# A change to a kernel

A Trainium2 kernel in Tile for eight cores. Each change is traced through the code before it is run; then its result is given, and at the end why.

## The inputs

From the reference program:

~~~python
kernel_name = 'mk_decoder_postln_d1_seqx_r4_31ab53'
~~~

The reference program's inputs, by name, type and shape, before any split over the cores:

~~~text
x: bfloat16 [4, 512, 512]
ctx_2048: bfloat16 [4, 512, 512]
L0_attn_ln_g: bfloat16 [512]
L0_attn_ln_b: bfloat16 [512]
L0_attn_Wq: bfloat16 [512, 512]
L0_attn_bq: bfloat16 [512]
L0_attn_Wk: bfloat16 [512, 512]
L0_attn_bk: bfloat16 [512]
L0_attn_Wv: bfloat16 [512, 512]
L0_attn_bv: bfloat16 [512]
L0_attn_Wo: bfloat16 [512, 512]
L0_attn_bo: bfloat16 [512]
L0_ffn_router_weight: bfloat16 [512, 64]
L0_ffn_gate_proj: bfloat16 [64, 512, 192]
L0_ffn_up_proj: bfloat16 [64, 512, 192]
L0_ffn_down_proj: bfloat16 [64, 192, 512]
~~~

## The kernel

This version passes the check below. Parts that the changes do not touch are left out, as marked.

~~~python
import numpy as np
import concourse.bass as bass
import concourse.tile as tile
from concourse import mybir
BF = mybir.dt.bfloat16
F16 = mybir.dt.float16
F32 = mybir.dt.float32
I32 = mybir.dt.int32
U32 = mybir.dt.uint32
ALU = mybir.AluOpType
AF = mybir.ActivationFunctionType
AX = mybir.AxisListType.X
GROUPS = [list(range(8))]
NEG = -1.0e9
SCALE = 1.0 / float(np.sqrt(32.0))
def input_shard_spec():
    b = ("core_a", "core_b")
    e = ("core_a", "core_b", "hbm")
    return {
        "x": (b, None, None),
        "ctx_2048": (b, None, None),
        "L0_ffn_gate_proj": (e, None, None),
        "L0_ffn_up_proj": (e, None, None),
        "L0_ffn_down_proj": (e, None, None),
    }
def _consts():
# ... lines 27 to 32 left out
    iotas = np.tile(np.repeat(np.arange(16.0), 8), 16)[None, :].repeat(128, 0)
# ... lines 34 to 44 left out
    trash = np.tile(2049.0 + p[:, None] + 128.0 * np.arange(2)[None, :], (1, 8))
    return cb.astype(np.float32), ch.astype(np.float32), trash.astype(np.float32)
def kernel(tc, ins, outs):
    nc = tc.nc
# ... lines 49 to 54 left out
    for c in range(8):
        aux[c, 1, :, 0:128] = NEG if c % 2 == 0 else 0.0
        aux[c, 2, :, 128:256] = 0.0 if c % 2 == 0 else NEG
    import ml_dtypes
    cb_d = nc.inline_tensor(cb_np, name="cst_b")
# ... lines 60 to 63 left out
    with contextlib.ExitStack() as es:
        W = es.enter_context(tc.sbuf_pool(name="w", bufs=1))
        wk = es.enter_context(tc.sbuf_pool(name="wk", bufs=2))
        es_at = contextlib.ExitStack()
        AT = es_at.enter_context(tc.sbuf_pool(name="at", bufs=1))
        ps = es.enter_context(tc.psum_pool(name="ps", bufs=1))
        def pa(name, shape=(128, 512), dt=F32):
            return ps.tile(list(shape), dt, tag="a", bufs=3, name=name)
        def pb(name):
            return ps.tile([128, 1024], F32, tag="b", bufs=2, name=name)
        om = ps.tile([128, 512], F32, tag="o", bufs=1, name="om")
        EV = mybir.EngineType
        es_m = contextlib.ExitStack()
# ... lines 77 to 79 left out
        wu = W.tile([128, 512], BF, name="wu")
        nc.vector.memset(wu[:], 0.0)
        half = W.tile([128, 4], F32, name="half")
# ... lines 83 to 87 left out
        xk = AT.tile([128, 4, 512], BF, name="xk")
        for i in range(4):
            xd = nc.sync.dma_start(out=xk[:, i, :], in_=ins["x"][0, bass.ds(blk[i], 128), :])
        id32 = W.tile([128, 128], F32, name="id32")
        nc.scalar.dma_start(out=id32[:], in_=cb_d[:, 0:128])
        gb = W.tile([128, 2, 4], BF, name="gb")
        nc.scalar.dma_start(out=gb[:, 0, :], in_=ins["L0_attn_ln_g"][:].rearrange("(p k) -> p k", k=4))
        nc.scalar.dma_start(out=gb[:, 1, :], in_=ins["L0_attn_ln_b"][:].rearrange("(p k) -> p k", k=4))
        def wload(name, eng, pat="(p k) n -> p k n"):
            t = AT.tile([128, 4, 512], BF, tag=name, name=name)
            kw = {"k": 4} if "(p k)" in pat else {"m": 4}
            eng.dma_start(out=t[:], in_=ins[name][:, :].rearrange(pat, **kw))
            return t
        st1 = AT.tile([128, 16, 768], BF, name="st1")
        st2 = AT.tile([128, 16, 768], BF, name="st2")
# ... lines 103 to 105 left out
        cb = W.tile([128, 512], BF, name="cb")
# ... lines 107 to 111 left out
        brow = AT.tile([12, 128], BF, name="brow")
        for i, n in enumerate(("bq", "bk", "bv")):
            nc.sync.dma_start(out=brow[4 * i:4 * i + 4, :], in_=ins["L0_attn_" + n][:].rearrange("(m p) -> m p", m=4))
        ctx = AT.tile([128, 4, 512], BF, name="ctx")
# ... lines 116 to 118 left out
        gbf = W.tile([128, 2, 4], F32, name="gbf")
        vh = AT.tile([128, 4, 16, 33], BF, name="vh")
        vl = AT.tile([128, 4, 16, 33], BF, name="vl")
        v2 = AT.tile([128, 4, 16, 33], BF, name="v2")
        pg = nc.dram_tensor("pg", [2304, 512], BF)
        xg = nc.dram_tensor("xg", [2048, 512], BF)
        def warm(n):
            for _ in range(n):
                nc.tensor.matmul(om[:, 392:512], wu[:, 0:128], wu[:, 0:120], start=True, stop=True)
        def ln_rs(mv):
            rs = wk.tile([128, 1], F32, tag="rs", bufs=8, name="rs")
            nc.gpsimd.tensor_scalar_add(rs[:], mv[:, 1:2], 1e-5)
            nc.gpsimd.tensor_tensor(rs[:], rs[:], half[:, 0:1], ALU.pow)
            return rs
        def ln_stats(y):
            st = wk.tile([128, 6], F32, tag="st", bufs=4, name="st")
            nc.vector.bn_stats(st[:], y)
            mv = wk.tile([128, 2], F32, tag="mv", bufs=8, name="mv")
            nc.vector.bn_aggr(mv[:], st[:])
            return mv, ln_rs(mv)
        def ln_apply(dst, y, mv, rs):
            nc.vector.tensor_scalar(dst, y, mv[:, 0:1], rs[:, 0:1], ALU.subtract, ALU.mult)
        warm(70)
        xn = AT.tile([128, 4, 512], F32, tag="A", name="xn")
        mv4 = wk.tile([128, 4, 2], F32, bufs=1, name="mv4")
        rs4 = wk.tile([128, 4], F32, bufs=1, name="rs4")
        nb4 = wk.tile([128, 4], F32, bufs=1, name="nb4")
        def stats4(i):
            st = wk.tile([128, 6], F32, tag="st", bufs=4, name="st")
            nc.vector.bn_stats(st[:], xk[:, i, :])
            nc.vector.bn_aggr(mv4[:, i, :], st[:])
        def rs_nb(i, n):
            r = rs4[:, i:i + n]
            nc.gpsimd.tensor_scalar_add(r, mv4[:, i:i + n, 1], 1e-5)
            nc.gpsimd.tensor_tensor(r, r, half[:, 0:n], ALU.pow)
        def nb_xn(i, n):
            nc.vector.scalar_tensor_tensor(nb4[:, i:i + n], mv4[:, i:i + n, 0], -1.0, rs4[:, i:i + n], ALU.mult, ALU.mult)
            for j in range(i, i + n):
                nc.scalar.activation(out=xn[:, j, :], in_=xk[:, j, :], func=AF.Identity, scale=rs4[:, j:j + 1], bias=nb4[:, j:j + 1])
# ... lines 158 to 168 left out
        xh = AT.tile([128, 4, 512], BF, tag="B", name="xh")
        xl = AT.tile([128, 4, 512], BF, tag="C", name="xl")
        for k in range(4):
# ... lines 172 to 176 left out
            if k:
                warm(2)
            nc.scalar.activation(out=xh[:, k, :], in_=tp[:], func=AF.Identity, scale=gbf[:, 0, k:k + 1])
            nc.vector.scalar_tensor_tensor(xl[:, k, :], tp[:], gbf[:, 0, k:k + 1], xh[:, k, :], ALU.mult, ALU.subtract)
        bps = pa("bps", [128, 12], BF)
        nc.tensor.transpose(bps[:], brow[:], ident[0:12, 0:12])
        bcol = W.tile([128, 12], F32, name="bcol")
        nc.vector.tensor_copy(bcol[:], bps[:])
        cbp = om[:, 0:12]
        def bias(i, w_):
            for m in range(4):
                for k in range(4):
                    nc.tensor.matmul(cbp[:, 4 * i + m:4 * i + m + 1], w_[:, k, 128 * m:128 * (m + 1)], gb[:, 1, k:k + 1], start=(k == 0), stop=(k == 3))
        bias(0, wq)
        bias(1, wkk)
        nc.vector.tensor_tensor(bcol[:, 0:8], bcol[:, 0:8], cbp[:, 0:8], ALU.add)
        wo = wload("L0_attn_Wo", nc.scalar, "(m p) n -> p m n")
        borow = AT.tile([1, 512], BF, name="borow")
        nc.scalar.dma_start(out=borow[:], in_=ins["L0_attn_bo"][:].rearrange("(o n) -> o n", o=1))
        wr = W.tile([128, 4, 64], BF, name="wr")
# ... lines 197 to 203 left out
        dn = [AT.tile([128, 4, 768], BF, tag=f"D{i}", name=f"dn{i}") for i in range(3)]
        def own(t, k):
            return t[:, k, :].rearrange("p (a o t) -> p a o t", a=2, o=2)[:, :, 0, :]
        st1v = st1[:].rearrange("p (m r) t -> p m r t", r=4)
        for mp in range(2):
            ms = slice(2 * mp, 2 * mp + 2)
            for m in (2 * mp, 2 * mp + 1):
                kp = pb("kp")
                cols = slice(128 * m, 128 * (m + 1))
                for k in range(4):
                    nc.tensor.matmul(kp[:, 0:512], wkk[:, k, cols], xh[:, k, :], start=(k == 0), stop=False)
                    nc.tensor.matmul(kp[:, 0:512], wkk[:, k, cols], xl[:, k, :], start=False, stop=(k == 3))
                for k in range(4):
                    qo = kp[:, 512:768].rearrange("p (a t) -> p a t", a=2)
                    nc.tensor.matmul(qo, wq[:, k, cols], own(xh, k), start=(k == 0), stop=False)
                    nc.tensor.matmul(qo, wq[:, k, cols], own(xl, k), start=False, stop=(k == 3))
                nc.scalar.activation(out=dn[0][:, m, 256:768], in_=kp[:, 0:512], func=AF.Identity, bias=bcol[:, 4 + m:5 + m])
                nc.vector.scalar_tensor_tensor(dn[1][:, m, 256:768], kp[:, 0:512], bcol[:, 4 + m:5 + m], dn[0][:, m, 256:768], ALU.add, ALU.subtract)
                nc.gpsimd.tensor_copy(dn[2][:, m, 256:768], dn[0][:, m, 256:768])
                nc.scalar.activation(out=dn[0][:, m, 0:256], in_=kp[:, 512:768], func=AF.Identity, bias=bcol[:, m:m + 1])
                nc.vector.scalar_tensor_tensor(dn[2][:, m, 0:256], kp[:, 512:768], bcol[:, m:m + 1], dn[0][:, m, 0:256], ALU.add, ALU.subtract)
                nc.gpsimd.tensor_copy(dn[1][:, m, 0:256], dn[0][:, m, 0:256])
            for b3 in range(3):
                for r in range(4):
                    eng = (nc.scalar if mp == 0 else nc.sync, nc.gpsimd, nc.sync)[b3]
                    eng.dma_start(out=st1v[32 * b3:32 * b3 + 32, ms, r, :], in_=dn[b3][32 * r:32 * r + 32, ms, :])
        cT = AT.tile([128, 4, 512], BF, tag="A", name="cT")
        st2v = st2[:].rearrange("p (m r) t -> p m r t", r=4)
        def ctxt(m):
            tp = pa("tpc", [128, 512], BF)
            for i in range(4):
                nc.tensor.transpose(tp[:, 128 * i:128 * (i + 1)], ctx[:, i, 128 * m:128 * (m + 1)], ident)
            nc.scalar.copy(cT[:, m, :], tp[:])
            if m == 3:
                for r in range(4):
                    for row in (0, 32):
                        nc.gpsimd.dma_start(out=st2v[row:row + 32, :, r, 256:768], in_=cT[32 * r:32 * r + 32, :, :])
        vps = {}
        def vproj(i, half_):
            if half_ == 0:
                vps[i] = pa("vp")
            vp = vps[i]
            for k in (0, 1) if half_ == 0 else (2, 3):
                nc.tensor.matmul(vp[:], xh[:, k, 128 * i:128 * (i + 1)], wv[:, k, :], start=(k == 0), stop=False)
                nc.tensor.matmul(vp[:], xl[:, k, 128 * i:128 * (i + 1)], wv[:, k, :], start=False, stop=(k == 3))
            if half_ == 1:
                vp3 = vp[:].rearrange("p (h d) -> p h d", h=16)
                nc.scalar.copy(vh[:, i, :, 0:32], vp3)
                nc.vector.tensor_tensor(vl[:, i, :, 0:32], vp3, vh[:, i, :, 0:32], ALU.subtract)
        def vbias():
            bias(2, wv)
            nc.vector.tensor_tensor(bcol[:, 8:12], bcol[:, 8:12], cbp[:, 8:12], ALU.add)
            for m in range(4):
                nc.vector.tensor_copy(bvr[:, 0, m, :], bcol[:, 8 + m:9 + m].to_broadcast([128, 128]))
                nc.vector.tensor_scalar(bvr[:, 1, m, :], bvr[:, 0, m, :], -1.0, bcol[:, 8 + m:9 + m], ALU.mult, ALU.add)
        nc.gpsimd.memset(v2[:, :, :, 32:33], 1.0)
        for i in range(4):
            nc.gpsimd.tensor_copy(v2[:, i, :, 0:32], ctx[:, i, :].rearrange("p (h d) -> p h d", h=16))
        gw = W.tile([128, 8, 4, 192], BF, name="gw")
        uw = W.tile([128, 8, 4, 192], BF, name="uw")
        d0 = W.tile([128, 8, 512], BF, name="d0")
        d1 = W.tile([128, 8, 512], BF, name="d1")
        gu1 = W.tile([128, 8, 4, 128], BF, name="gu1")
        ch = W.tile([128, 2336], F16, name="ch")
        trash = W.tile([128, 16], F32, name="trash")
        nc.gpsimd.dma_start(out=ch[:], in_=ch_d[:, :])
        nc.gpsimd.dma_start(out=trash[:], in_=tr_d[:, :])
        bvr = AT.tile([128, 2, 4, 128], BF, name="bvr")
        def g_load(q):
            e2 = slice(2 * q, 2 * q + 2)
            nc.sync.dma_start(out=gw[:, e2], in_=ins["L0_ffn_gate_proj"][e2, :, :].rearrange("e (p k) n -> p e k n", k=4))
            nc.gpsimd.tensor_copy(gu1[:, e2, :, 0:64], gw[:, e2, :, 128:192])
        def u_load(q):
            e2 = slice(2 * q, 2 * q + 2)
            nc.sync.dma_start(out=uw[:, e2], in_=ins["L0_ffn_up_proj"][e2, :, :].rearrange("e (p k) n -> p e k n", k=4))
            nc.gpsimd.tensor_copy(gu1[:, e2, :, 64:128], uw[:, e2, :, 128:192])
        def d_load(q):
            e4 = slice(4 * q, 4 * q + 4)
            nc.sync.dma_start(out=d0[:, e4], in_=ins["L0_ffn_down_proj"][e4, 0:128, :].rearrange("e p n -> p e n"))
            nc.sync.dma_start(out=d1[0:64, e4], in_=ins["L0_ffn_down_proj"][e4, 128:192, :].rearrange("e p n -> p e n"))
        def z_load(a, n):
            nc.sync.dma_start(out=pg[128 * a:128 * (a + n), :].rearrange("(a p) d -> p a d", p=128), in_=wu[:].unsqueeze(1).to_broadcast([128, n, 512]))
# ... lines 286 to 295 left out
        class Attention:
            def __init__(self, sx, r0, vs, post):
                self.sx, self.r0, self.vs, self.post = sx, r0, vs, post
                self.nm, self.P = {}, {}
            def q(self, hd, a):
                return self.sx[:, hd, 128 * a:128 * a + 128]
            def k(self, hd, lo, hi):
                return self.sx[:, hd, 256 + lo:256 + hi]
            def p1(self, a, u):
                g, c = u // 4, u % 4
                if c == 0:
                    self.nm[a, g] = wk.tile([128, 8 if a == 0 else 4], BF, tag=f"nm{a}", bufs=3, name="nm")
                xa = pa("s1")
                if a == 0:
                    for j in range(2):
                        hd = 2 * u + j
                        nc.tensor.matmul(xa[:, 256 * j:256 * j + 256], self.q(hd, 0), self.k(hd, 0, 256), start=True, stop=True)
                        nc.tensor.matmul(xa[:, 256 * j:256 * j + 128], ident, tri, start=False, stop=True, skip_group_check=True)
                    nc.vector.reduce_max(self.nm[a, g][:, 2 * c:2 * c + 2], xa[:].rearrange("p (j k) -> p j k", j=2), axis=AX, negate=True)
                else:
                    nc.tensor.matmul(xa[:], self.q(u, 1), self.k(u, 0, 512), start=True, stop=True)
                    nc.tensor.matmul(xa[:, 256:384], ident, tri, start=False, stop=True, skip_group_check=True)
                    nc.vector.reduce_max(self.nm[a, g][:, c:c + 1], xa[:], axis=AX, negate=True)
            def row(self, a, g):
                n = 8 if a == 0 else 4
                mt = om[0:n, 264:392]
                nc.tensor.matmul(mt, self.nm[a, g][:], ident, start=True, stop=True)
                mts = wk.tile([8, 128], BF, tag="mts", bufs=3, name="mts")
                nc.vector.tensor_copy(mts[0:n, :], mt)
                rd = nc.sync.dma_start(out=self.sx[self.r0:self.r0 + 1, n * g:n * g + n, 128 * a:128 * a + 128], in_=mts[0:n, :])
                with tc.issue_after(rd.ins):
                    paced.pop(0)()
            def s2(self, a, u):
                tt = pb("s2")
                nk = 2 if a == 0 else 4
                for j in range(8 // nk):
                    hd = 8 // nk * u + j
                    for kb in range(nk):
                        c0 = 128 * (nk * j + kb)
                        nc.tensor.matmul(tt[:, c0:c0 + 128], self.k(hd, 128 * kb, 128 * kb + 128), self.q(hd, a), start=True, stop=True)
                        if kb == 2 * a:
                            nc.tensor.matmul(tt[:, c0:c0 + 128], tri, ident, start=False, stop=True, skip_group_check=True)
                t = AT.tile([128, 1024], F16, tag="pT", bufs=5, name="pT")
                nc.scalar.activation(out=t[:], in_=tt[:], func=AF.Exp, scale=SCALE)
                self.P[a, u] = t
            def av(self, a, g):
                n, nk = (8, 2) if a == 0 else (4, 4)
                o0 = 0 if a == 0 else 132 * (g % 2)
                o = om[:, o0:o0 + 33 * n].rearrange("p (i d) -> p i d", i=n)
                for i in range(n):
                    src = self.P[a, 2 * g + 2 * i // n]
                    i2 = i % (n // 2)
                    c, tot = 0, nk * len(self.vs)
                    for kb in range(nk):
                        c0 = 128 * (nk * i2 + kb)
                        for v_ in self.vs:
                            nc.tensor.matmul(o[:, i, :], src[:, c0:c0 + 128], v_[:, kb, n * g + i, :], start=(c == 0), stop=(c == tot - 1))
                            c += 1
                rc = wk.tile([128, 8, 1], F32, tag="rc", bufs=2, name="rc")
                nc.vector.reciprocal(rc[:, 0:n], o[:, :, 32:33])
                aof = wk.tile([128, 256], F32, tag="aof", bufs=2, name="aof")
                nc.vector.tensor_tensor(aof[:, 0:32 * n].rearrange("p (i d) -> p i d", i=n), o[:, :, 0:32], rc[:, 0:n].to_broadcast([128, n, 32]), ALU.mult)
                self.post(a, g, aof[:, 0:32 * n])
        aoT = AT.tile([128, 4, 2, 2, 128], BF, tag="B", name="aoT")
        hls = {}
        def post1(a, g, aof):
            w_ = 256 if a == 0 else 128
            hl = wk.tile([128, 2, 256], BF, tag="hl", bufs=4, name="hl")
            nc.scalar.copy(hl[:, 0, 0:w_], aof)
            nc.vector.tensor_tensor(hl[:, 1, 0:w_], aof, hl[:, 0, 0:w_], ALU.subtract)
            for m in range(w_ // 128):
                hls[a, w_ // 128 * g + m] = hl[:, :, 128 * m:128 * m + 128]
        xr = AT.tile([128, 2, 512], F32, tag="L0_attn_Wk", name="xr")
        xrp = AT.tile([128, 2, 2, 512], BF, tag="L0_attn_Wq", name="xrp")
        def resid():
            cps = pa("cps")
            for m in range(4):
                for f in range(2):
                    nc.tensor.matmul(cps[:], bvr[:, f, m, :], wo[:, m, :], start=(m == 0 and f == 0), stop=False)
            nc.tensor.matmul(cps[:], cb[0:1, 384:512], borow[:], start=False, stop=True)
            for a in range(2):
                nc.vector.tensor_tensor(xr[:, a, :], cps[:], xk[:, 2 * a, :], ALU.add)
                nc.gpsimd.tensor_copy(xrp[:, a, 0, :], xr[:, a, :])
                nc.gpsimd.tensor_tensor(xrp[:, a, 1, :], xr[:, a, :], xrp[:, a, 0, :], ALU.subtract)
        yps = {}
        def aot(a, ms):
            tp = pa("tpo", [128, 4, 2, 128], BF)
            for i, m in enumerate(ms):
                for f in range(2):
                    nc.tensor.transpose(tp[:, i, f, :], hls[a, m][:, f, :], ident)
            nc.scalar.copy(aoT[:, ms[0]:ms[-1] + 1, a], tp[:, 0:len(ms)])
        def wom(a, ms):
            if 0 in ms:
                yps[a] = pa("yp")
                for f in range(2):
                    nc.tensor.matmul(yps[a][:], ident, xrp[:, a, f, :], start=(f == 0), stop=False)
            for m in ms:
                for f in range(2):
                    nc.tensor.matmul(yps[a][:], aoT[:, m, a, f, :], wo[:, m, :], start=False, stop=(m == 3 and f == 1))
        x1 = AT.tile([128, 2, 512], F32, tag="A", name="x1")
        x1hls = AT.tile([128, 2, 16, 64], BF, tag="D0", name="x1hls")
        def ln1(a):
            yp = yps[a]
            mv, rs = ln_stats(yp[:])
            nb = wk.tile([128, 1], F32, tag="nb", bufs=4, name="nb")
            nc.vector.scalar_tensor_tensor(nb[:], mv[:, 0:1], -1.0, rs[:], ALU.mult, ALU.mult)
            v = lambda t: t.rearrange("p (h d) -> p h d", h=16)
            nc.scalar.activation(out=x1hls[:, a, :, 0:32], in_=v(yp[:]), func=AF.Identity, scale=rs[:, 0:1], bias=nb[:, 0:1])
            ln_apply(x1[:, a, :], yp[:], mv, rs)
            nc.vector.tensor_tensor(x1hls[:, a, :, 32:64], v(x1[:, a, :]), x1hls[:, a, :, 0:32], ALU.subtract)
        def x1t(a):
            for g in range(2):
                tq = pa("tpq", [64, 8, 128], BF)
                for i in range(8):
                    nc.tensor.transpose(tq[:, i, :], x1hls[:, a, 8 * g + i, :], ident)
                (nc.scalar.copy if g == 0 else nc.vector.tensor_copy)(st2[0:64, 8 * g:8 * g + 8, 128 * a:128 * a + 128], tq[:])
        y2 = AT.tile([128, 2, 512], F32, tag="L0_attn_Wv", name="y2")
        ysts = wk.tile([128, 2, 4, 6], F32, bufs=1, name="ysts")
        def post2(a, g, aof):
            w_ = 256 if a == 0 else 128
            cols = slice(w_ * g, w_ * g + w_)
            (nc.vector if a == 1 and g == 3 else nc.gpsimd).tensor_tensor(y2[:, a, cols], aof, x1[:, a, cols], ALU.add)
            nc.vector.bn_stats(ysts[:, a, g, :], y2[:, a, cols])
        x2f = W.tile([128, 2, 512], F32, name="x2f")
        x2 = W.tile([128, 2, 512], BF, name="x2")
        x2T = AT.tile([128, 4, 256], F32, tag="C", name="x2T")
        wr32 = W.tile([128, 4, 64], F32, name="wr32")
        nc.gpsimd.tensor_copy(wr32[:], wr[:])
        wt = W.tile([128, 8, 2, 8], BF, name="wt")
        m8 = W.tile([128, 2, 8], F32, name="m8")
        nm = W.tile([128, 2], F32, name="nmr")
        sm = W.tile([128, 2], F32, name="sm")
        ex = W.tile([128, 2, 64], F32, name="ex")
        em = W.tile([128, 2, 64], F32, name="em")
        def ln2(a):
            mv = wk.tile([128, 2], F32, tag="mv", bufs=8, name="mv")
            nc.vector.bn_aggr(mv[:], ysts[:, a, 0:2 + 2 * a, :].rearrange("p m s -> p (m s)"))
            rs = ln_rs(mv)
            ln_apply(x2f[:, a, :], y2[:, a, :], mv, rs)
        def x2t(a):
            tq = pa("tpr", [128, 4, 128])
            for k in range(4):
                nc.tensor.transpose(tq[:, k, :], x2f[:, a, k::4], id32[:])
            nc.scalar.copy(x2T[:, :, 128 * a:128 * (a + 1)], tq[:])
            nc.gpsimd.tensor_copy(x2[:, a, :], x2f[:, a, :])
        def router(a):
            lp = pa("lp", [128, 64])
            for k in range(4):
                nc.tensor.matmul(lp[:], x2T[:, k, 128 * a:128 * (a + 1)], wr32[:, k, :], start=(k == 0), stop=(k == 3))
            nc.vector.max(m8[:, a, :], lp[:])
            nc.vector.tensor_scalar_mul(nm[:, a:a + 1], m8[:, a, 0:1], -1.0)
            nc.scalar.activation(out=ex[:, a, :], in_=lp[:], func=AF.Exp, bias=nm[:, a:a + 1])
            nc.vector.tensor_scalar_max(ex[:, a, :], ex[:, a, :], 1e-30)
            nc.vector.scalar_tensor_tensor(em[:, a, :], lp[:], m8[:, a, 7:8], ex[:, a, :], ALU.is_ge, ALU.mult, accum_out=sm[:, a:a + 1])
            nc.vector.reciprocal(sm[:, a:a + 1], sm[:, a:a + 1])
            nc.vector.tensor_scalar_mul(wt[:, :, a, :], em[:, a, :].rearrange("p (s e) -> p s e", s=8), sm[:, a:a + 1])
        s_, c_ = Attention(st1, 96, (vh, vl), post1), Attention(st2, 64, (v2,), post2)
        plan = [
            ("V00 V01 Q0 Q1 V10 Q2 Q3 V11 P0 P1 R00 P2 P3 V20 Q4 Q5 R10 S00 Q6 V21 S01 Q7 C0 P4 P5 A00 R01 P6 S10 P7 V30 P8 S11 V31 P9 R11 S02", s_),
            ("P10 C1 P11 A10 S03 VB P12 R12 S12 P13 A01 P14 C2 S13 P15 RS T00 A11 C3 R13 S14 T01 S15 W0 N0 A12 S16 S17", s_),
            ("X0", s_), ("Q0 Q1", c_), ("A13 T10 W10", s_), ("Q2 Q3", c_), ("T11 W11 N1", s_), ("Q4 Q5 R00 Q6 Q7 S00 R01 S01", c_),
            ("X1", s_), ("P0 P1 S02 P2 S03 P3 A00 P4 R10 P5 A01 P6 P7 S10 P8 R11 P9 L0 S11 P10 P11 S12 M0 A10 P12 R12 P13 S13 O0 P14 A11 P15 S14 R13 S15 A12 S16 S17 A13 L1", c_),
        ]
        for ops, at in plan:
            for op in ops.split():
                k_, v_ = op[0], op[1:]
                if op == "VB":
                    vbias()
                elif op == "RS":
                    resid()
                elif k_ == "P":
                    at.p1(1, int(v_))
                elif k_ == "Q":
                    at.p1(0, int(v_))
                elif k_ == "R":
                    at.row(int(v_[0]), int(v_[1]))
                elif k_ == "S":
                    at.s2(int(v_[0]), int(v_[1]))
                elif k_ == "A":
                    at.av(int(v_[0]), int(v_[1]))
                elif k_ == "C":
                    ctxt(int(v_))
                elif k_ == "V":
                    vproj(int(v_[0]), int(v_[1]))
                elif k_ == "T":
                    aot(int(v_[0]), {"00": [0, 1], "01": [2, 3], "10": [0, 1, 2], "11": [3]}[v_])
                elif k_ == "W":
                    wom(int(v_[0]), {"0": [0, 1, 2, 3], "10": [0, 1, 2], "11": [3]}[v_])
                elif k_ == "N":
                    ln1(int(v_))
                elif k_ == "X":
                    x1t(int(v_))
                elif k_ == "L":
                    ln2(int(v_))
                elif k_ == "M":
                    x2t(int(v_))
                elif k_ == "O":
                    router(int(v_))
        warm(10)
        x2t(1)
        warm(4)
        router(1)
        warm(28)
        sj = wk.tile([128, 1], F32, name="sj")
        nc.scalar.activation(out=sj[:], in_=sm[:, 1:2], func=AF.Silu)
        wall = W.tile([128, 8, 2, 8], BF, name="wall")
        with tc.collective(replica_groups=GROUPS, shared_outs=[wall[:], xg[:, :]], sems=3) as cc:
# ... lines 503 to 505 left out
            for a in range(2):
                incs.append(cc.remote_dma_broadcast_einops(xg[1024 * a:1024 * (a + 1), :], x2[:, a, :], remote_sem=cc.sems[1 + a],
                                                           repeat="R p d -> S (R p) d"))
            cc.wait_inc(cc.sems[0], i1, acquire=[wall[:]])
# ... lines 510 to 512 left out
        MO = es.enter_context(tc.sbuf_pool(name="mo", bufs=1, reuse_waits="tile"))
        x2l = MO.tile([128, 2, 512], BF, name="x2l")
        for a in range(2):
            nc.gpsimd.tensor_tensor(x2l[:, a, :], x2f[:, a, :], x2[:, a, :], ALU.subtract)
        wl = W.tile([128, 16, 8], F16, name="wl")
        mk = W.tile([128, 16, 8], BF, name="mk")
        wv4 = wall[:].rearrange("p (b h) a e -> p b h a e", h=2)
        for bk, (hh, a) in enumerate(((0, 0), (1, 0), (1, 1), (0, 1))):
            nc.vector.tensor_single_scalar(mk[:].rearrange("p (b k) e -> p b k e", k=4)[:, :, bk, :], wv4[:, :, hh, a, :], 0.0, ALU.is_gt)
        pp = pa("pos")
        nc.tensor.matmul(pp[:, 0:128], ustr, mk[:].rearrange("p c e -> p (c e)"), start=True, stop=False)
        for c in range(15):
            nc.tensor.matmul(pp[:, 8 * (c + 1):128].rearrange("p (c e) -> p c e", e=8), ones,
                             mk[:, c:c + 1, :].to_broadcast([128, 15 - c, 8]), start=False, stop=(c == 14))
        for bk, (hh, a) in enumerate(((0, 0), (1, 0), (1, 1), (0, 1))):
            nc.vector.tensor_copy(wl[:].rearrange("p (b k) e -> p b k e", k=4)[:, :, bk, :], wv4[:, :, hh, a, :])
        off = W.tile([128, 128], F32, name="off")
        nc.vector.tensor_scalar(off[:], mk[:].rearrange("p c e -> p (c e)"), -4096.0, 4096.0, ALU.mult, ALU.add)
        pi = W.tile([128, 128], I32, name="pi")
        nc.vector.tensor_tensor(pi[:], pp[:, 0:128], off[:], ALU.add)
        hi_i = W.tile([128, 2, 128], I32, name="hi_i")
        nc.vector.tensor_single_scalar(hi_i[:, 0, :], pi[:], 4, ALU.arith_shift_right)
        nc.vector.tensor_single_scalar(hi_i[:, 1, :], pi[:], 15, ALU.bitwise_and)
        hl16 = W.tile([128, 2, 128], F16, name="hl16")
        nc.vector.tensor_copy(hl16[:], hi_i[:])
        H = MO.tile([128, 16, 128], F16, name="H")
        L = MO.tile([128, 16, 128], F16, name="L")
        RW = MO.tile([128, 2, 16, 128], F16, name="RW")
# ... lines 541 to 548 left out
        for f in range(2):
            D = pa("D", [128, 128])
# ... lines 551 to 553 left out
        E2 = MO.tile([128, 2, 8, 2, 16], F16, name="E2")
        E3 = MO.tile([128, 2, 16, 16], F32, name="E3")
        S = W.tile([128, 2, 16], F32, name="S")
        gidx = W.tile([128, 16], U32, name="gidx")
        tz = W.tile([128, 16], F32, name="tz")
        sidx = W.tile([128, 16], U32, name="sidx")
        S2 = pa("S2")
        for f in range(2):
            nc.vector.tensor_tensor(E2[:, f], Ds[f][:].rearrange("p (s e o) -> p e o s", e=8, o=1).to_broadcast([128, 8, 2, 16]),
                                    emask.unsqueeze(3).to_broadcast([128, 8, 2, 16]), ALU.mult)
            nc.tensor.matmul(S2[:, 256 * f:256 * f + 256], rmat, E2[:, f].rearrange("p e b s -> p (e b s)"), start=True, stop=True)
            nc.vector.tensor_tensor(E3[:, f], S2[:, 256 * f:256 * f + 256].rearrange("p (x s) -> p x s", s=16), lomask.unsqueeze(1).to_broadcast([128, 16, 16]), ALU.mult)
            nc.vector.reduce_sum(S[:, f, :], E3[:, f], axis=AX)
            if f == 0:
                nc.vector.tensor_scalar(gidx[:], S[:, 0, :], -1.0, 0.0, ALU.add, ALU.max)
                warm(24)
        nc.vector.scalar_tensor_tensor(tz[:], S[:, 0, :], 0.0, trash[:], ALU.is_equal, ALU.mult)
        nc.vector.scalar_tensor_tensor(sidx[:], S[:, 0, :], -1.0, tz[:], ALU.add, ALU.add)
        es_x = contextlib.ExitStack()
        es_x.enter_context(tc.manual_schedule(engines={EV.Pool}))
        xs, xeTs, gps, hs_, scat = {}, {}, {}, {}, {}
        hbuf = [MO.tile([128, 512], BF, name=f"hbuf{i}") for i in range(3)]
        for i in range(3):
            nc.vector.memset(hbuf[i][64:128, 256:512], 0.0)
        def gather(e):
            for b in range(2):
                xs[e, b] = MO.tile([128, 512], BF, tag="xs", bufs=16, name="xs")
                nc.gpsimd.indirect_dma_start(out=xs[e, b][:], out_offset=None, in_=xg[:, :],
                                             in_offset=bass.IndirectOffsetOnAxis(ap=gidx[:, 2 * e + b:2 * e + b + 1], axis=0))
        def xpose(e):
            tp = pa("tpe", [128, 4, 256], BF)
            for b in range(2):
                for k in range(4):
                    nc.tensor.transpose(tp[:, k, 128 * b:128 * (b + 1)], xs[e, b][:, k::4], ident)
            xeTs[e] = MO.tile([128, 4, 256], BF, tag="xeT", bufs=3, name="xeT")
            nc.vector.tensor_copy(xeTs[e][:], tp[:])
        def gateup(e):
            gp = pb("gp")
            for w_, off_ in ((gw[:, e, :, 0:128], 0), (uw[:, e, :, 0:128], 256), (gu1[:, e], 512)):
                for k in range(4):
                    nc.tensor.matmul(gp[:, off_:off_ + 256], w_[:, k, :], xeTs[e][:, k, :], start=(k == 0), stop=(k == 3))
            s0 = MO.tile([128, 512], BF, tag="s0", bufs=2, name="s0")
            hh = hbuf[e % 3]
            nc.scalar.activation(out=s0[:, 0:256], in_=gp[:, 0:256], func=AF.Silu)
            nc.vector.tensor_tensor(hh[:, 0:256], s0[:, 0:256], gp[:, 256:512], ALU.mult)
            nc.scalar.activation(out=s0[0:64, 256:512], in_=gp[0:64, 512:768], func=AF.Silu)
            nc.vector.tensor_tensor(hh[0:64, 256:512], s0[0:64, 256:512], gp[64:128, 512:768], ALU.mult)
            hs_[e] = hh
        def down(e):
            for b in range(2):
                yp = pa("yp2")
                nc.tensor.matmul(yp[:], hs_[e][:, 128 * b:128 * b + 128], d0[:, e, :], start=True, stop=False)
                nc.tensor.matmul(yp[:], hs_[e][:, 256 + 128 * b:256 + 128 * b + 128], d1[:, e, :], start=False, stop=True)
                ys = MO.tile([128, 512], BF, tag="ys", bufs=12, name="ys")
                nc.scalar.activation(out=ys[:], in_=yp[:], func=AF.Copy, scale=S[:, 1, 2 * e + b:2 * e + b + 1])
                scat[e, b] = ys
        def scatter(e):
            first = None
            for b in range(2):
                c = 2 * e + b
                di = nc.gpsimd.indirect_dma_start(out=pg[:, :], out_offset=bass.IndirectOffsetOnAxis(ap=sidx[:, c:c + 1], axis=0),
                                                  in_=scat[e, b][:], in_offset=None, compute_op=ALU.add)
                if b == 1:
                    tc.declare_no_dep(di.ins, first.ins, reason="the two halves of an expert hold different tokens")
                first = di
# ... lines 619 to 632 left out
        part = MO.tile([128, 2, 8, 512], BF, name="part")
# ... lines 634 to 647 left out
        xo = MO.tile([128, 2, 512], BF, name="xo")
# ... lines 649 to 656 left out
        fin = MO.tile([128, 2, 8, 512], BF, name="fin")
# ... lines 658 to 670 left out
~~~

## The check

Each version is built for the chip and then run in the instruction-level simulator with its race detector on. The run must end, and the outputs must be finite and agree with the reference within bounds. A version can fail by a data race, a semaphore race, a deadlock, NaN or inf, wrong values, a read of memory that it has not written, or a refusal by the build. The simulator fills memory that was never written with NaN and refuses most reads of bytes that still belong to an earlier tile. Tile gives a tile its slot at its first write; tiles of one tag take their slots in the order in which the code first writes them, while other ready work may be reordered; a deadlock over slots is found when the kernel is built.

## Change 1, to the kernel above

~~~diff
--- before.py
+++ after.py
@@ -69,8 +69,10 @@
         ps = es.enter_context(tc.psum_pool(name="ps", bufs=1))
         def pa(name, shape=(128, 512), dt=F32):
             return ps.tile(list(shape), dt, tag="a", bufs=3, name=name)
-        def pb(name):
-            return ps.tile([128, 1024], F32, tag="b", bufs=2, name=name)
+        def pb(name, shape=(128, 512), dt=F32):
+            return ps.tile(list(shape), dt, tag="b", bufs=3, name=name)
+        def py(name):
+            return ps.tile([128, 512], F32, tag="y", bufs=1, name=name)
         om = ps.tile([128, 512], F32, tag="o", bufs=1, name="om")
         EV = mybir.EngineType
         es_m = contextlib.ExitStack()
@@ -208,40 +210,42 @@
         for mp in range(2):
             ms = slice(2 * mp, 2 * mp + 2)
             for m in (2 * mp, 2 * mp + 1):
-                kp = pb("kp")
+                kp, qp = pa("kp"), pb("qp")
                 cols = slice(128 * m, 128 * (m + 1))
                 for k in range(4):
-                    nc.tensor.matmul(kp[:, 0:512], wkk[:, k, cols], xh[:, k, :], start=(k == 0), stop=False)
-                    nc.tensor.matmul(kp[:, 0:512], wkk[:, k, cols], xl[:, k, :], start=False, stop=(k == 3))
+                    nc.tensor.matmul(kp[:], wkk[:, k, cols], xh[:, k, :], start=(k == 0), stop=False)
+                    nc.tensor.matmul(kp[:], wkk[:, k, cols], xl[:, k, :], start=False, stop=(k == 3))
                 for k in range(4):
-                    qo = kp[:, 512:768].rearrange("p (a t) -> p a t", a=2)
+                    qo = qp[:, 0:256].rearrange("p (a t) -> p a t", a=2)
                     nc.tensor.matmul(qo, wq[:, k, cols], own(xh, k), start=(k == 0), stop=False)
                     nc.tensor.matmul(qo, wq[:, k, cols], own(xl, k), start=False, stop=(k == 3))
-                nc.scalar.activation(out=dn[0][:, m, 256:768], in_=kp[:, 0:512], func=AF.Identity, bias=bcol[:, 4 + m:5 + m])
-                nc.vector.scalar_tensor_tensor(dn[1][:, m, 256:768], kp[:, 0:512], bcol[:, 4 + m:5 + m], dn[0][:, m, 256:768], ALU.add, ALU.subtract)
+                nc.scalar.activation(out=dn[0][:, m, 256:768], in_=kp[:], func=AF.Identity, bias=bcol[:, 4 + m:5 + m])
+                nc.vector.scalar_tensor_tensor(dn[1][:, m, 256:768], kp[:], bcol[:, 4 + m:5 + m], dn[0][:, m, 256:768], ALU.add, ALU.subtract)
                 nc.gpsimd.tensor_copy(dn[2][:, m, 256:768], dn[0][:, m, 256:768])
-                nc.scalar.activation(out=dn[0][:, m, 0:256], in_=kp[:, 512:768], func=AF.Identity, bias=bcol[:, m:m + 1])
-                nc.vector.scalar_tensor_tensor(dn[2][:, m, 0:256], kp[:, 512:768], bcol[:, m:m + 1], dn[0][:, m, 0:256], ALU.add, ALU.subtract)
+                nc.scalar.activation(out=dn[0][:, m, 0:256], in_=qp[:, 0:256], func=AF.Identity, bias=bcol[:, m:m + 1])
+                nc.vector.scalar_tensor_tensor(dn[2][:, m, 0:256], qp[:, 0:256], bcol[:, m:m + 1], dn[0][:, m, 0:256], ALU.add, ALU.subtract)
                 nc.gpsimd.tensor_copy(dn[1][:, m, 0:256], dn[0][:, m, 0:256])
             for b3 in range(3):
                 for r in range(4):
                     eng = (nc.scalar if mp == 0 else nc.sync, nc.gpsimd, nc.sync)[b3]
                     eng.dma_start(out=st1v[32 * b3:32 * b3 + 32, ms, r, :], in_=dn[b3][32 * r:32 * r + 32, ms, :])
-        cT = AT.tile([128, 4, 512], BF, tag="A", name="cT")
+        cT = AT.tile([128, 4, 512], BF, tag="D1", name="cT")
         st2v = st2[:].rearrange("p (m r) t -> p m r t", r=4)
+        cdone = []
         def ctxt(m):
-            tp = pa("tpc", [128, 512], BF)
+            tp = pb("tpc", [128, 512], BF)
             for i in range(4):
                 nc.tensor.transpose(tp[:, 128 * i:128 * (i + 1)], ctx[:, i, 128 * m:128 * (m + 1)], ident)
             nc.scalar.copy(cT[:, m, :], tp[:])
-            if m == 3:
+            cdone.append(m)
+            if len(cdone) == 4:
                 for r in range(4):
                     for row in (0, 32):
                         nc.gpsimd.dma_start(out=st2v[row:row + 32, :, r, 256:768], in_=cT[32 * r:32 * r + 32, :, :])
         vps = {}
         def vproj(i, half_):
             if half_ == 0:
-                vps[i] = pa("vp")
+                vps[i] = pb("vp")
             vp = vps[i]
             for k in (0, 1) if half_ == 0 else (2, 3):
                 nc.tensor.matmul(vp[:], xh[:, k, 128 * i:128 * (i + 1)], wv[:, k, :], start=(k == 0), stop=False)
@@ -303,7 +307,7 @@
                 return self.sx[:, hd, 256 + lo:256 + hi]
             def p1(self, a, u):
                 g, c = u // 4, u % 4
-                if c == 0:
+                if (a, g) not in self.nm:
                     self.nm[a, g] = wk.tile([128, 8 if a == 0 else 4], BF, tag=f"nm{a}", bufs=3, name="nm")
                 xa = pa("s1")
                 if a == 0:
@@ -328,14 +332,14 @@
             def s2(self, a, u):
                 tt = pb("s2")
                 nk = 2 if a == 0 else 4
-                for j in range(8 // nk):
-                    hd = 8 // nk * u + j
+                for j in range(4 // nk):
+                    hd = 4 // nk * u + j
                     for kb in range(nk):
                         c0 = 128 * (nk * j + kb)
                         nc.tensor.matmul(tt[:, c0:c0 + 128], self.k(hd, 128 * kb, 128 * kb + 128), self.q(hd, a), start=True, stop=True)
                         if kb == 2 * a:
                             nc.tensor.matmul(tt[:, c0:c0 + 128], tri, ident, start=False, stop=True, skip_group_check=True)
-                t = AT.tile([128, 1024], F16, tag="pT", bufs=5, name="pT")
+                t = AT.tile([128, 512], F16, tag="pT", bufs=10, name="pT")
                 nc.scalar.activation(out=t[:], in_=tt[:], func=AF.Exp, scale=SCALE)
                 self.P[a, u] = t
             def av(self, a, g):
@@ -343,8 +347,8 @@
                 o0 = 0 if a == 0 else 132 * (g % 2)
                 o = om[:, o0:o0 + 33 * n].rearrange("p (i d) -> p i d", i=n)
                 for i in range(n):
-                    src = self.P[a, 2 * g + 2 * i // n]
-                    i2 = i % (n // 2)
+                    src = self.P[a, 4 * g + 4 * i // n]
+                    i2 = i % (n // 4)
                     c, tot = 0, nk * len(self.vs)
                     for kb in range(nk):
                         c0 = 128 * (nk * i2 + kb)
@@ -368,7 +372,7 @@
         xr = AT.tile([128, 2, 512], F32, tag="L0_attn_Wk", name="xr")
         xrp = AT.tile([128, 2, 2, 512], BF, tag="L0_attn_Wq", name="xrp")
         def resid():
-            cps = pa("cps")
+            cps = py("cps")
             for m in range(4):
                 for f in range(2):
                     nc.tensor.matmul(cps[:], bvr[:, f, m, :], wo[:, m, :], start=(m == 0 and f == 0), stop=False)
@@ -379,14 +383,14 @@
                 nc.gpsimd.tensor_tensor(xrp[:, a, 1, :], xr[:, a, :], xrp[:, a, 0, :], ALU.subtract)
         yps = {}
         def aot(a, ms):
-            tp = pa("tpo", [128, 4, 2, 128], BF)
+            tp = pb("tpo", [128, 4, 2, 128], BF)
             for i, m in enumerate(ms):
                 for f in range(2):
                     nc.tensor.transpose(tp[:, i, f, :], hls[a, m][:, f, :], ident)
             nc.scalar.copy(aoT[:, ms[0]:ms[-1] + 1, a], tp[:, 0:len(ms)])
         def wom(a, ms):
             if 0 in ms:
-                yps[a] = pa("yp")
+                yps[a] = py("yp")
                 for f in range(2):
                     nc.tensor.matmul(yps[a][:], ident, xrp[:, a, f, :], start=(f == 0), stop=False)
             for m in ms:
@@ -405,7 +409,7 @@
             nc.vector.tensor_tensor(x1hls[:, a, :, 32:64], v(x1[:, a, :]), x1hls[:, a, :, 0:32], ALU.subtract)
         def x1t(a):
             for g in range(2):
-                tq = pa("tpq", [64, 8, 128], BF)
+                tq = pb("tpq", [64, 8, 128], BF)
                 for i in range(8):
                     nc.tensor.transpose(tq[:, i, :], x1hls[:, a, 8 * g + i, :], ident)
                 (nc.scalar.copy if g == 0 else nc.vector.tensor_copy)(st2[0:64, 8 * g:8 * g + 8, 128 * a:128 * a + 128], tq[:])
@@ -433,13 +437,13 @@
             rs = ln_rs(mv)
             ln_apply(x2f[:, a, :], y2[:, a, :], mv, rs)
         def x2t(a):
-            tq = pa("tpr", [128, 4, 128])
+            tq = pb("tpr", [128, 4, 128])
             for k in range(4):
                 nc.tensor.transpose(tq[:, k, :], x2f[:, a, k::4], id32[:])
             nc.scalar.copy(x2T[:, :, 128 * a:128 * (a + 1)], tq[:])
             nc.gpsimd.tensor_copy(x2[:, a, :], x2f[:, a, :])
         def router(a):
-            lp = pa("lp", [128, 64])
+            lp = pb("lp", [128, 64])
             for k in range(4):
                 nc.tensor.matmul(lp[:], x2T[:, k, 128 * a:128 * (a + 1)], wr32[:, k, :], start=(k == 0), stop=(k == 3))
             nc.vector.max(m8[:, a, :], lp[:])
@@ -450,47 +454,38 @@
             nc.vector.reciprocal(sm[:, a:a + 1], sm[:, a:a + 1])
             nc.vector.tensor_scalar_mul(wt[:, :, a, :], em[:, a, :].rearrange("p (s e) -> p s e", s=8), sm[:, a:a + 1])
         s_, c_ = Attention(st1, 96, (vh, vl), post1), Attention(st2, 64, (v2,), post2)
-        plan = [
-            ("V00 V01 Q0 Q1 V10 Q2 Q3 V11 P0 P1 R00 P2 P3 V20 Q4 Q5 R10 S00 Q6 V21 S01 Q7 C0 P4 P5 A00 R01 P6 S10 P7 V30 P8 S11 V31 P9 R11 S02", s_),
-            ("P10 C1 P11 A10 S03 VB P12 R12 S12 P13 A01 P14 C2 S13 P15 RS T00 A11 C3 R13 S14 T01 S15 W0 N0 A12 S16 S17", s_),
-            ("X0", s_), ("Q0 Q1", c_), ("A13 T10 W10", s_), ("Q2 Q3", c_), ("T11 W11 N1", s_), ("Q4 Q5 R00 Q6 Q7 S00 R01 S01", c_),
-            ("X1", s_), ("P0 P1 S02 P2 S03 P3 A00 P4 R10 P5 A01 P6 P7 S10 P8 R11 P9 L0 S11 P10 P11 S12 M0 A10 P12 R12 P13 S13 O0 P14 A11 P15 S14 R13 S15 A12 S16 S17 A13 L1", c_),
-        ]
-        for ops, at in plan:
-            for op in ops.split():
-                k_, v_ = op[0], op[1:]
-                if op == "VB":
-                    vbias()
-                elif op == "RS":
-                    resid()
-                elif k_ == "P":
-                    at.p1(1, int(v_))
-                elif k_ == "Q":
-                    at.p1(0, int(v_))
-                elif k_ == "R":
-                    at.row(int(v_[0]), int(v_[1]))
-                elif k_ == "S":
-                    at.s2(int(v_[0]), int(v_[1]))
-                elif k_ == "A":
-                    at.av(int(v_[0]), int(v_[1]))
-                elif k_ == "C":
-                    ctxt(int(v_))
-                elif k_ == "V":
-                    vproj(int(v_[0]), int(v_[1]))
-                elif k_ == "T":
-                    aot(int(v_[0]), {"00": [0, 1], "01": [2, 3], "10": [0, 1, 2], "11": [3]}[v_])
-                elif k_ == "W":
-                    wom(int(v_[0]), {"0": [0, 1, 2, 3], "10": [0, 1, 2], "11": [3]}[v_])
-                elif k_ == "N":
-                    ln1(int(v_))
-                elif k_ == "X":
-                    x1t(int(v_))
-                elif k_ == "L":
-                    ln2(int(v_))
-                elif k_ == "M":
-                    x2t(int(v_))
-                elif k_ == "O":
-                    router(int(v_))
+        plan = """
+            s.VB s.V10 s.V00 s.V11 s.Q1 s.Q0 s.Q3 s.V01 s.Q2 s.RS s.Q7 s.Q4 s.Q6 s.R00 s.V30 s.Q5 s.V31 s.V20 s.R01 s.V21 s.P5 s.P2
+            s.P1 s.S02 s.S01 s.P3 s.S06 s.S07 s.S03 s.S04 s.P0 s.S00 s.P8 s.S05 s.R10 s.C0 s.A00 s.P7 s.P4 s.P6 s.C1 s.P9 s.S10
+            s.S13 s.S11 s.A01 s.S12 s.T00 s.R11 s.P11 s.P10 s.A10 s.P14 s.P12 s.R12 s.P13 s.T01 s.C2 s.S17 s.S16 s.W0 s.S15 s.N0
+            s.S19 s.S14 s.P15 s.S111 s.S18 s.R13 s.S110 s.A11 s.C3 w5 s.A12 s.S114 s.S112 s.S113 s.S115 s.X0 s.A13 s.T10 w10 s.W10
+            s.T11 c.Q0 c.Q7 s.W11 c.Q2 s.N1 c.Q6 c.Q1 w13 c.Q3 c.Q4 w5 c.Q5 c.R00 w29 s.X1 c.R01 w20 c.P7 c.P2 c.S01 c.P14 c.P0
+            c.S04 c.P8 c.P6 c.S03 c.P3 c.S02 c.P1 c.S06 c.P5 c.S00 c.P4 c.S07 c.R10 c.P9 c.P11 c.A00 c.S05 c.R11 c.P15 c.P10 w5
+            c.S11 c.S12 c.S13 c.P13 c.R12 c.P12 c.S15 c.S16 c.S14 c.A01 c.S17 c.S10 c.R13 c.S111 c.S19 c.A11 c.S110 c.S18 c.L0 w5
+            c.A10 c.S115 c.S113 c.S112 c.A12 c.S114 c.M0 c.A13 c.O0 c.L1 w47 w9
+        """
+        for op in plan.split():
+            if op[0] == "w":
+                warm(int(op[1:]))
+                continue
+            at = s_ if op[0] == "s" else c_
+            k_, v_ = op[2], op[3:]
+            if v_ == "B":
+                vbias()
+            elif v_ == "S":
+                resid()
+            elif k_ == "P":
+                at.p1(1, int(v_))
+            elif k_ == "Q":
+                at.p1(0, int(v_))
+            elif k_ in "RSAV":
+                {"R": at.row, "S": at.s2, "A": at.av, "V": vproj}[k_](int(v_[0]), int(v_[1:]))
+            elif k_ == "T":
+                aot(int(v_[0]), {"00": [0, 1], "01": [2, 3], "10": [0, 1, 2], "11": [3]}[v_])
+            elif k_ == "W":
+                wom(int(v_[0]), {"0": [0, 1, 2, 3], "10": [0, 1, 2], "11": [3]}[v_])
+            else:
+                {"C": ctxt, "N": ln1, "X": x1t, "L": ln2, "M": x2t, "O": router}[k_](int(v_))
         warm(10)
         x2t(1)
         warm(4)
@@ -588,16 +583,16 @@
             xeTs[e] = MO.tile([128, 4, 256], BF, tag="xeT", bufs=3, name="xeT")
             nc.vector.tensor_copy(xeTs[e][:], tp[:])
         def gateup(e):
-            gp = pb("gp")
-            for w_, off_ in ((gw[:, e, :, 0:128], 0), (uw[:, e, :, 0:128], 256), (gu1[:, e], 512)):
+            gp, gq = pb("gp"), pb("gq", [128, 256])
+            for w_, dst in ((gw[:, e, :, 0:128], gp[:, 0:256]), (uw[:, e, :, 0:128], gp[:, 256:512]), (gu1[:, e], gq[:])):
                 for k in range(4):
-                    nc.tensor.matmul(gp[:, off_:off_ + 256], w_[:, k, :], xeTs[e][:, k, :], start=(k == 0), stop=(k == 3))
+                    nc.tensor.matmul(dst, w_[:, k, :], xeTs[e][:, k, :], start=(k == 0), stop=(k == 3))
             s0 = MO.tile([128, 512], BF, tag="s0", bufs=2, name="s0")
             hh = hbuf[e % 3]
             nc.scalar.activation(out=s0[:, 0:256], in_=gp[:, 0:256], func=AF.Silu)
             nc.vector.tensor_tensor(hh[:, 0:256], s0[:, 0:256], gp[:, 256:512], ALU.mult)
-            nc.scalar.activation(out=s0[0:64, 256:512], in_=gp[0:64, 512:768], func=AF.Silu)
-            nc.vector.tensor_tensor(hh[0:64, 256:512], s0[0:64, 256:512], gp[64:128, 512:768], ALU.mult)
+            nc.scalar.activation(out=s0[0:64, 256:512], in_=gq[0:64, :], func=AF.Silu)
+            nc.vector.tensor_tensor(hh[0:64, 256:512], s0[0:64, 256:512], gq[64:128, :], ALU.mult)
             hs_[e] = hh
         def down(e):
             for b in range(2):
~~~

### Trace

1. Hunks in order.
   - `pb` becomes one bank, `bufs=3`; a new `py` tag "y" has one bank.
   - The K/Q projection splits `kp` into `kp` (tag a) and `qp` (tag b).
   - `cT` moves from tag "A" to "D1". `ctxt` moves to `pb`, with a `cdone` list.
   - `vproj` moves to `pb`. `p1` allocates `nm` on the first visit to a group.
   - `s2` and `av` use half-size units, with `pT` at [128,512], `bufs=10`.
   - `resid` and `wom` use `py`. `aot`, `x1t`, `x2t` and `router` use `pb`.
   - The plan becomes one permuted list with `w` entries. `gateup` splits `gp` into `gp` and `gq`.

2. PSUM space. Before: a 3 banks, b 2 tiles of 4096 B = 4 banks, o 1, total 8. After: 3 + 3 + 1 + 1 = 8. Tile shapes: `tpo` is 4·2·128·2 = 2048 B, `tpq` 8·128·2 = 2048 B, `tpr` 4·128·4 = 2048 B, and `gq` 1024 B. Each fits one bank, which is the Trainium skill's limit for one matmul output (PSUM page). `pT`: 10·1024 B replaces 5·2048 B, so the space is equal.

3. Does the projection still write and read the same things? `kp[:]` holds 512 columns, `qp[:, 0:256]` 256. Both start at k=0 with `xh` and stop at k=3 with `xl`, and the readers use the new names. K and Q groups still sit in different banks, so one group's start cannot clear the other's bits.

4. `cT` on "D1": 4·512·2 = 4096 B inside `dn1`'s 6144 B. The last readers of `dn[1]` are the `st1v` DMAs, which precede. Tag "A" is now xn then x1, and `xn` is read before the plan. C0, C1, C2, C3 come in that order, so `len(cdone) == 4` fires at C3, after every write of `cT`, and before c.Q0. Closed by `if len(cdone) == 4:`.

5. Parser. "s.VB" gives `v_ == "B"`, "s.RS" gives "S". "s.S111" gives a=1, u=int("11")=11. "s.V10" gives `vproj(1, 0)`. "w29" is caught first by `op[0] == "w"`. "s.W10" and "s.T11" index dict keys that exist. R entries number 6 for s and 6 for c, the same 12 pops of `paced` as the old plan.

6. s2/av indices. For a=0, nk=2: `4 // nk` is 2 heads per unit, u 0..7, `hd = 2u + j`. `av` with n=8 reads `P[0, 4g + i//2]`, `i2 = i % 2`. For i=5, g=1: P[0,6], head 13, i2=1; `n*g+i` is 13. For a=1, nk=4: one head per unit, u 0..15, `P[1, 4g+i]`, i2 = i % 1 = 0. Both agree.

7. Does every read in the plan follow its producer?
   - s Q: Q1 Q0 Q3 Q2 precede R00; Q7 Q4 Q6 Q5 precede R01. S02, S01 follow R00 and S06, S07 follow R01.
   - s P: P2 P1 P3 P0 before R10; P5 P7 P4 P6 before R11; P8 P9 P11 P10 before R12; P14 P12 P13 P15 before R13. S17 follows R11, S19 follows R12, S114 follows R13.
   - A00 has S02 S01 S03 S00; A01 has 06 07 04 05; A10 has 10 13 11 12; A11 has 17 16 15 14; A12 has 19 111 18 110; A13 has 114 112 113 115.
   - V21 ends V before any A and before T00, so `aoT` on "B" can replace `xh`. VB precedes RS, so `bvr` is written. Wk and Wq are finished before RS.
   - c: X0 precedes Q; X1 precedes c.P7. R00 follows Q0 Q2 Q1 Q3 and R01 follows Q7 Q6 Q4 Q5. R10 has P2 P0 P3 P1; R11 has P7 P6 P5 P4; R12 has P8 P9 P11 P10; R13 has P14 P15 P13 P12. A11 has 15 16 14 17, A10 has 11 12 13 10. L0 follows A00 and A01, M0 follows L0, O0 follows M0, L1 follows A13.

8. `pT` occupancy. s: eight live at A00, then 4 + 3 = 7 at A01; eight at A11. c: S01 04 03 02 06 00 07 = 7, A00 leaves 3, S05 makes 4, S11 12 13 make 7, S15 16 14 make 10, A01 leaves 6, S17 10 111 19 make 10, A11 leaves 6, then 8. The peak is 10 against `bufs=10`, so no Exp waits on a later `av`.

9. Other pools. `vp`: V10 and V00 open together, V11 and V01 close them: two of three. `hl` at bufs 4: A00, A01, T00 frees one, A10, T01 frees one, then A11 A12 A13 join A10: four. "y": `cps` is read by the `xr` adds, then yp0 by N0, then W10 starts yp1; its open group is alone in its bank, and T11's transposes lie in b. `gateup` takes 2 of 3 b slots per expert, the pair being released by the vector and scalar reads.

10. `nm1` at `bufs=3`. s: P5 opens (1,1), P2 opens (1,0), P8 opens (1,2); R10 and R11 then release before P14 opens (1,3). c: P7 opens (1,1), P2 opens (1,0), P14 opens (1,3), P8 opens (1,2) before any c.R1x. That makes four live tiles for three slots. Does it deadlock? P8's `reduce_max` waits for a slot that R10 frees first. R10 needs the reduces of P2 P0 P3 P1; of these P3 and P1 come after P8 in code.

11. If VectorE keeps code order, P8's reduce blocks P3's and P1's, R10 never starts, and there is a cycle. If VectorE is scheduled freely, P3, P1, P6, P5 and P4 are ready: their `nm` tiles have slots. P8's `s1` holds one of three a banks, and the other two carry P6 P3 P1 P5 P4 in turn; the S units use b. R10's matmul then goes in PE order, its slot is released and P8's reduce takes it. P9 comes after R10. So PE order alone closes no cycle.

12. The deciding lines are 77 to 79, which enter `es_m` and are left out. What they hold to order is unseen; the printed `es_x` holds only `EV.Pool`. Ready work may be reordered elsewhere, while tiles of one tag keep order; no later `nm1` tile is jumped here. The printed lines therefore do not prove a cycle.

13. `om`: warm at 392:512 clears the bank's bits by start, but each `av` and `bias` group is issued whole within one op, and every `w` entry is between ops. With bits clear, finished columns keep data. The warm matmuls serialize against readers of `om` by dependency tracking.

14. Weighing. Indices, spaces and producers close. The riskiest place is the fourth `nm1` tile at c.P8 with `bufs=3`: it is a slot deadlock if VectorE is held to code order, and otherwise P3 and P1 overtake it and R10 frees a slot. A pass is the likelier forecast, with deadlock as the clear alternative.

Verdict before the run: it passes the check (chance of passing: 64 in 100).

### Result

The version passed the check.

## Why change 1 passed

A near version deadlocked:

~~~text
concourse.bass_interp.DeadlockException: Deadlock detected!
Tile x1_494 (needed by I-941, InstTensorScalarPtr from kernel.py::142) is waiting for a slot of tag 'A' of pool 'at' (bufs=1); all of that tag's slots are held by cT_473.
If the tiles on a line above must be live at the same time, raise bufs= for their tag or give some of them another tag.
Core 0, ins I-942, InstTensorTensor from kernel.py::407 deadlocked waiting for instruction I-941, InstTensorScalarPtr from kernel.py::142 to complete in instruction I-942
Core 0, ins I-1205, InstMatmult from kernel.py::412 deadlocked waiting for instruction I-942, InstTensorTensor from kernel.py::407 to complete in instruction I-1205
[cut]
~~~

From that version to this one:

~~~diff
--- before.py
+++ after.py
@@ -230,6 +230,7 @@
                     eng = (nc.scalar if mp == 0 else nc.sync, nc.gpsimd, nc.sync)[b3]
                     eng.dma_start(out=st1v[32 * b3:32 * b3 + 32, ms, r, :], in_=dn[b3][32 * r:32 * r + 32, ms, :])
-        cT = AT.tile([128, 4, 512], BF, tag="A", name="cT")
+        cT = AT.tile([128, 4, 512], BF, tag="D1", name="cT")
         st2v = st2[:].rearrange("p (m r) t -> p m r t", r=4)
+        cdone = []
         def ctxt(m):
             tp = pb("tpc", [128, 512], BF)
@@ -237,5 +238,6 @@
                 nc.tensor.transpose(tp[:, 128 * i:128 * (i + 1)], ctx[:, i, 128 * m:128 * (m + 1)], ident)
             nc.scalar.copy(cT[:, m, :], tp[:])
-            if m == 3:
+            cdone.append(m)
+            if len(cdone) == 4:
                 for r in range(4):
                     for row in (0, 32):
@@ -454,12 +456,12 @@
         s_, c_ = Attention(st1, 96, (vh, vl), post1), Attention(st2, 64, (v2,), post2)
         plan = """
-            s.VB s.V10 s.V00 s.RS s.Q1 s.Q2 s.Q3 s.V01 s.Q0 s.V11 s.Q5 s.Q6 s.R00 s.Q4 s.Q7 s.V20 s.P0 s.P7 s.V21 s.R01 s.S01 s.P3
-            s.S02 s.S03 s.P4 s.S00 s.P14 s.V30 s.S05 s.A00 s.S04 s.S07 s.P1 s.S06 s.P6 s.P5 s.P8 s.A01 s.P2 s.R11 s.T00 s.P10 s.V31
-            s.P12 s.C3 s.T01 s.R10 s.P9 s.S17 s.P11 s.W0 s.S10 s.N0 s.R12 s.S11 s.S13 s.S12 s.P13 s.S14 s.P15 s.S15 s.A10 s.R13
-            s.S16 s.S18 s.S111 w4 s.S19 s.S110 w8 s.S114 s.A11 s.S115 s.S112 s.S113 s.A12 s.X0 s.A13 s.T10 s.C2 c.Q6 s.W10 s.T11
-            c.Q7 c.Q3 s.W11 c.Q0 s.N1 c.Q2 c.Q5 s.C1 s.C0 c.Q4 c.Q1 w17 c.R01 w22 s.X1 c.R00 w3 c.S04 c.S05 c.S07 c.P4 c.P0 c.P1
-            c.S06 c.P9 c.S01 c.P3 c.P2 c.S02 c.P7 c.A01 c.P5 c.S00 c.R10 c.P10 c.P6 c.S03 c.P11 c.P8 c.R11 c.P13 c.S11 c.S12 c.P14
-            c.S13 c.R12 c.P15 c.S10 c.P12 c.S14 c.S16 c.S15 c.A00 c.S17 c.S19 c.R13 c.S111 c.S110 c.A10 c.S18 c.L0 w11 c.A11 c.S113
-            c.S112 c.S115 c.A12 c.S114 c.M0 c.A13 c.O0 c.L1 w47 w9
+            s.VB s.V10 s.V00 s.V11 s.Q1 s.Q0 s.Q3 s.V01 s.Q2 s.RS s.Q7 s.Q4 s.Q6 s.R00 s.V30 s.Q5 s.V31 s.V20 s.R01 s.V21 s.P5 s.P2
+            s.P1 s.S02 s.S01 s.P3 s.S06 s.S07 s.S03 s.S04 s.P0 s.S00 s.P8 s.S05 s.R10 s.C0 s.A00 s.P7 s.P4 s.P6 s.C1 s.P9 s.S10
+            s.S13 s.S11 s.A01 s.S12 s.T00 s.R11 s.P11 s.P10 s.A10 s.P14 s.P12 s.R12 s.P13 s.T01 s.C2 s.S17 s.S16 s.W0 s.S15 s.N0
+            s.S19 s.S14 s.P15 s.S111 s.S18 s.R13 s.S110 s.A11 s.C3 w5 s.A12 s.S114 s.S112 s.S113 s.S115 s.X0 s.A13 s.T10 w10 s.W10
+            s.T11 c.Q0 c.Q7 s.W11 c.Q2 s.N1 c.Q6 c.Q1 w13 c.Q3 c.Q4 w5 c.Q5 c.R00 w29 s.X1 c.R01 w20 c.P7 c.P2 c.S01 c.P14 c.P0
+            c.S04 c.P8 c.P6 c.S03 c.P3 c.S02 c.P1 c.S06 c.P5 c.S00 c.P4 c.S07 c.R10 c.P9 c.P11 c.A00 c.S05 c.R11 c.P15 c.P10 w5
+            c.S11 c.S12 c.S13 c.P13 c.R12 c.P12 c.S15 c.S16 c.S14 c.A01 c.S17 c.S10 c.R13 c.S111 c.S19 c.A11 c.S110 c.S18 c.L0 w5
+            c.A10 c.S115 c.S113 c.S112 c.A12 c.S114 c.M0 c.A13 c.O0 c.L1 w47 w9
         """
         for op in plan.split():
~~~

The fault in the near version was the slot of `cT`. In the near version `cT` has `tag="A"` in pool `at`, the one-slot tag that `xn` and `x1` also use. Its message says `x1_494` waits for tag 'A', held by `cT_473`. `ctxt` writes `cT`, and its only readers are the eight `st2v` DMAs, which `if m == 3:` issues at C3. That plan issues `s.C3` first, then `s.N0`, whose `ln_apply` first writes `x1`, and only later `s.C2`, `c.Q6`, `s.C1`, `s.C0`. So `x1` waits for a `cT` still being written; the message adds that a matmul waits on the `x1hls` subtraction, likely a transpose in `x1t`. `s.X0` precedes `s.C2` in that plan, so with the tensor queue in plan order the transposes of C2, C1 and C0 stand behind that matmul, and `cT` is never finished: a cycle.

Three edits concern `cT`. `tag="D1"` takes `cT` off `x1`'s slot; the tag's earlier holder `dn1` is read only by the `st1v` DMAs, issued before the plan, and no later tile printed uses it. The order C0, C1, C2, C3 sends the copies after the last write, under `if len(cdone) == 4:` as it would under `if m == 3:`. The tag matters here too: this plan has `s.N0` before `s.C3`, so on "A" the first write of `x1` would again wait for a `cT` not yet finished; whether that closes a cycle was not run. The old plan had C3 before N0 and was safe on "A". No run separates the three edits (not run).

On a chip. No chip run of this version is shown, and a pass in the simulator leaves that open.

The trace in hindsight. Step 4 decided it: `cT` on "D1", last readers of `dn[1]` earlier, copies after C3. It did not say that `s.N0` precedes `s.C3`, so that on "A" `x1` would have waited for `cT` here too; the risk was closed without being named.

Step 8 holds on a recount. On the s side eight units precede A00, which leaves four; S10, S13 and S11 come before A01, so 4 + 3 = 7, and eight are live at A11. On the c side S15, S16 and S14 bring the count to 10 before A01, and S111 and S19 bring it to 10 again before A11, so the peak is 10.

Steps 10 to 12 left open whether four `nm1` tiles over `bufs=3` deadlock; the pass settles that they do not, though not which order avoided it. Step 12 rested on left-out lines.

To carry over. When a schedule is permuted, check for each one-slot tag that every write and read of the earlier tile is issued before the next tile's first write, here all four `ctxt` calls and their DMAs against `ln1`; otherwise, if one of them stands behind that first write, there is a cycle, and the tile needs another tag, the tag a higher `bufs=`, or the plan another order.
